# Vector-engine step reordered: attention residual and the LayerNorm statistics that follow it run one step earlier, with one tensor-engine wait widened

A Trainium2 kernel in raw Bass, reviewed for correctness before it was run.

## The reference

~~~python
import numpy as np
import jax
import jax.numpy as jnp
def _softmax(x, axis=-1):
    return jax.nn.softmax(x, axis=axis)
def _gelu(x):
    return jax.nn.gelu(x, approximate=True)
def _silu(x):
    return jax.nn.silu(x)
def _sigmoid(x):
    return jax.nn.sigmoid(x)
def _layernorm(x, axis=-1, eps=1e-05):
    m = jnp.mean(x, axis=axis, keepdims=True)
    v = jnp.var(x, axis=axis, keepdims=True)
    return (x - m) / jnp.sqrt(v + eps)
def _scatter_add(tgt, idx, src, axis=0):
    return tgt.at[idx].add(src)
def _segment_sum(src, seg, n):
    return jax.ops.segment_sum(src, seg, n)
kernel_name = 'mk_lm_tower_d1_tok_ids256_r4_a9478b'
def setup_inputs(seed: int=0):
    np.random.seed(seed)
    _w = jnp.asarray
    def _rec_inputs():
        import jax
        import jax.numpy as jnp
        _rk = jax.random.key(seed)
        x = jax.random.randint(jax.random.fold_in(_rk, 1), (128, 128), 0, 100001, jnp.int32)
        return x
    x = _rec_inputs()
    def _L0_tok_setup():
        import jax, jax.numpy as jnp
        import numpy as np
        NUM_ITEMS = 25000
        D = 64
        FOURIER_DIM = 64
        VISIT_DIM = 24
        RESIDUAL_SCALE = 0.1
        LN_EPS = 1e-05
        def _layer_norm(x, gamma, beta):
            mu = jnp.mean(x, axis=-1, keepdims=True)
            var = jnp.mean(jnp.square(x - mu), axis=-1, keepdims=True)
            return (x - mu) * jax.lax.rsqrt(var + LN_EPS) * gamma + beta
        key = jax.random.key(seed)
        ks = jax.random.split(key, 12)
        item_ids = jax.random.randint(ks[0], (128, 512), 0, NUM_ITEMS + 1)
        emb_table = 0.02 * jax.random.normal(ks[1], (NUM_ITEMS + 1, D), dtype=jnp.float32)
        emb_table = emb_table.at[0].set(0.0)
        geo_table = jax.random.normal(ks[2], (NUM_ITEMS + 1, FOURIER_DIM), dtype=jnp.float32)
        visit_table = jax.random.uniform(ks[3], (NUM_ITEMS + 1, VISIT_DIM), dtype=jnp.float32)
        def xavier(k, fan_in, fan_out):
            lim = np.sqrt(6.0 / (fan_in + fan_out))
            return jax.random.uniform(k, (fan_in, fan_out), jnp.float32, -lim, lim)
        w_item = xavier(ks[4], D, D)
        b_item = jnp.zeros((D,), jnp.float32)
        w_geo = xavier(ks[5], FOURIER_DIM, D)
        b_geo = jnp.zeros((D,), jnp.float32)
        w_visit = xavier(ks[6], VISIT_DIM, D)
        b_visit = jnp.zeros((D,), jnp.float32)
        w_fuse = xavier(ks[7], 3 * D, D)
        b_fuse = jnp.zeros((D,), jnp.float32)
        ln_gamma = jnp.ones((D,), jnp.float32)
        ln_beta = jnp.zeros((D,), jnp.float32)
        return dict(item_ids=item_ids, emb_table=emb_table, geo_table=geo_table, visit_table=visit_table, w_item=w_item, b_item=b_item, w_geo=w_geo, b_geo=b_geo, w_visit=w_visit, b_visit=b_visit, w_fuse=w_fuse, b_fuse=b_fuse, ln_gamma=ln_gamma, ln_beta=ln_beta)
    _L0_tok_all = _L0_tok_setup()
    _L0_tok_in = {k: v for k, v in _L0_tok_all.items() if k in ('emb_table', 'geo_table', 'visit_table', 'w_item', 'b_item', 'w_geo', 'b_geo', 'w_visit', 'b_visit', 'w_fuse', 'b_fuse', 'ln_gamma', 'ln_beta')}
    del _L0_tok_all
    def _L0_attn_setup():
        import jax, jax.numpy as jnp
        import numpy as np
        DIM = 64
        HEADS = 4
        HEAD_DIM = DIM // HEADS
        SCALE = HEAD_DIM ** (-0.5)
        key = jax.random.key(seed)
        ks = jax.random.split(key, 9)
        B, N, C = (2, 1024, DIM)
        x = jax.random.normal(ks[0], (B, N, C), dtype=jnp.float32)
        lim = np.sqrt(6.0 / (C + C)).astype(np.float32)
        def w(k):
            return jax.random.uniform(k, (C, C), dtype=jnp.float32, minval=-lim, maxval=lim)
        return {'x': x, 'Wq': w(ks[1]), 'bq': jnp.zeros((C,), jnp.float32), 'Wk': w(ks[2]), 'bk': jnp.zeros((C,), jnp.float32), 'Wv': w(ks[3]), 'bv': jnp.zeros((C,), jnp.float32), 'Wo': w(ks[4]), 'bo': jnp.zeros((C,), jnp.float32)}
    _L0_attn_all = _L0_attn_setup()
    _L0_attn_in = {k: v for k, v in _L0_attn_all.items() if k in ('Wq', 'bq', 'Wk', 'bk', 'Wv', 'bv', 'Wo', 'bo')}
    del _L0_attn_all
    def _L0_ffn_setup():
        import jax, jax.numpy as jnp
        import numpy as np
        B, S, D = (8, 1024, 64)
        H = 4 * D
        CAPACITY = 0.5
        key = jax.random.key(seed)
        ks = jax.random.split(key, 6)
        x = jax.random.normal(ks[0], (B, S, D), dtype=jnp.float32)
        attention_mask = jnp.zeros((B, 1, 1, S), dtype=jnp.float32)
        wr = jax.random.normal(ks[1], (D, 1), dtype=jnp.float32) * 0.02
        br = jnp.zeros((1,), dtype=jnp.float32)
        w1 = jax.random.normal(ks[2], (D, H), dtype=jnp.float32) * 0.02
        b1 = jnp.zeros((H,), dtype=jnp.float32)
        w2 = jax.random.normal(ks[3], (H, D), dtype=jnp.float32) * 0.02
        b2 = jnp.zeros((D,), dtype=jnp.float32)
        return {'x': x, 'attention_mask': attention_mask, 'wr': wr, 'br': br, 'w1': w1, 'b1': b1, 'w2': w2, 'b2': b2}
    _L0_ffn_all = _L0_ffn_setup()
    _L0_ffn_in = {k: v for k, v in _L0_ffn_all.items() if k in ('attention_mask', 'wr', 'br', 'w1', 'b1', 'w2', 'b2')}
    del _L0_ffn_all
    return {'x': x, 'L0_tok_emb_table': _L0_tok_in['emb_table'], 'L0_tok_geo_table': _L0_tok_in['geo_table'], 'L0_tok_visit_table': _L0_tok_in['visit_table'], 'L0_tok_w_item': _L0_tok_in['w_item'], 'L0_tok_b_item': _L0_tok_in['b_item'], 'L0_tok_w_geo': _L0_tok_in['w_geo'], 'L0_tok_b_geo': _L0_tok_in['b_geo'], 'L0_tok_w_visit': _L0_tok_in['w_visit'], 'L0_tok_b_visit': _L0_tok_in['b_visit'], 'L0_tok_w_fuse': _L0_tok_in['w_fuse'], 'L0_tok_b_fuse': _L0_tok_in['b_fuse'], 'L0_tok_ln_gamma': _L0_tok_in['ln_gamma'], 'L0_tok_ln_beta': _L0_tok_in['ln_beta'], 'L0_attn_Wq': _L0_attn_in['Wq'], 'L0_attn_bq': _L0_attn_in['bq'], 'L0_attn_Wk': _L0_attn_in['Wk'], 'L0_attn_bk': _L0_attn_in['bk'], 'L0_attn_Wv': _L0_attn_in['Wv'], 'L0_attn_bv': _L0_attn_in['bv'], 'L0_attn_Wo': _L0_attn_in['Wo'], 'L0_attn_bo': _L0_attn_in['bo'], 'L0_ffn_attention_mask': _L0_ffn_in['attention_mask'], 'L0_ffn_wr': _L0_ffn_in['wr'], 'L0_ffn_br': _L0_ffn_in['br'], 'L0_ffn_w1': _L0_ffn_in['w1'], 'L0_ffn_b1': _L0_ffn_in['b1'], 'L0_ffn_w2': _L0_ffn_in['w2'], 'L0_ffn_b2': _L0_ffn_in['b2']}
def reference(x, L0_tok_emb_table, L0_tok_geo_table, L0_tok_visit_table, L0_tok_w_item, L0_tok_b_item, L0_tok_w_geo, L0_tok_b_geo, L0_tok_w_visit, L0_tok_b_visit, L0_tok_w_fuse, L0_tok_b_fuse, L0_tok_ln_gamma, L0_tok_ln_beta, L0_attn_Wq, L0_attn_bq, L0_attn_Wk, L0_attn_bk, L0_attn_Wv, L0_attn_bv, L0_attn_Wo, L0_attn_bo, L0_ffn_attention_mask, L0_ffn_wr, L0_ffn_br, L0_ffn_w1, L0_ffn_b1, L0_ffn_w2, L0_ffn_b2):
    import jax
    import jax.numpy as jnp
    def _L0_tok_ref(item_ids, emb_table, geo_table, visit_table, w_item, b_item, w_geo, b_geo, w_visit, b_visit, w_fuse, b_fuse, ln_gamma, ln_beta):
        import jax, jax.numpy as jnp
        import numpy as np
        NUM_ITEMS = 25000
        D = 64
        FOURIER_DIM = 64
        VISIT_DIM = 24
        RESIDUAL_SCALE = 0.1
        LN_EPS = 1e-05
        def _layer_norm(x, gamma, beta):
            mu = jnp.mean(x, axis=-1, keepdims=True)
            var = jnp.mean(jnp.square(x - mu), axis=-1, keepdims=True)
            return (x - mu) * jax.lax.rsqrt(var + LN_EPS) * gamma + beta
        gelu = lambda x: jax.nn.gelu(x, approximate=False)
        safe_ids = jnp.clip(item_ids, 0, emb_table.shape[0] - 1)
        item_emb = emb_table[safe_ids]
        fourier_feat = geo_table[safe_ids]
        visit_feat = visit_table[safe_ids]
        item_h = gelu(item_emb @ w_item + b_item)
        geo_h = gelu(fourier_feat @ w_geo + b_geo)
        visit_h = gelu(visit_feat @ w_visit + b_visit)
        cat = jnp.concatenate([item_h, geo_h, visit_h], axis=-1)
        fused = _layer_norm(gelu(cat @ w_fuse + b_fuse), ln_gamma, ln_beta)
        valid_mask = (item_ids != 0)[..., None].astype(fused.dtype)
        fused = fused * valid_mask
        return item_emb + RESIDUAL_SCALE * fused
    def _L0_attn_ref(x, Wq, bq, Wk, bk, Wv, bv, Wo, bo):
        import jax, jax.numpy as jnp
        import numpy as np
        DIM = 64
        HEADS = 4
        HEAD_DIM = DIM // HEADS
        SCALE = HEAD_DIM ** (-0.5)
        B, N, C = x.shape
        x = jnp.clip(x, -10000.0, 10000.0)
        def heads(t):
            return t.reshape(B, N, HEADS, HEAD_DIM).transpose(0, 2, 1, 3)
        q = heads((x @ Wq.T + bq).astype(jnp.float32))
        k = heads((x @ Wk.T + bk).astype(jnp.float32))
        v = heads((x @ Wv.T + bv).astype(jnp.float32))
        attn = jnp.einsum('bhnd,bhmd->bhnm', q, k) * SCALE
        attn = jax.nn.softmax(attn, axis=-1)
        out = jnp.einsum('bhnm,bhmd->bhnd', attn, v)
        out = out.transpose(0, 2, 1, 3).reshape(B, N, C)
        out = out.astype(jnp.bfloat16).astype(jnp.float32)
        return out @ Wo.T + bo
    def _L0_ffn_ref(x, attention_mask, wr, br, w1, b1, w2, b2):
        import jax, jax.numpy as jnp
        import numpy as np
        B, S, D = (8, 1024, 64)
        H = 4 * D
        CAPACITY = 0.5
        b, s, d = x.shape
        weights = (jnp.einsum('bsd,do->bso', x, wr) + br)[..., 0]
        k = max(1, int(CAPACITY * s))
        kk = k - 1 if k > 1 else 1
        _, idx = jax.lax.top_k(weights, k)
        sel_idx = idx[:, :kk]
        sel = jnp.take_along_axis(x, sel_idx[:, :, None], axis=1)
        h = jax.nn.gelu(jnp.einsum('bkd,dh->bkh', sel, w1) + b1)
        y = jnp.einsum('bkh,hd->bkd', h, w2) + b2
        w_sel = jnp.take_along_axis(weights, sel_idx, axis=1)
        y = y * w_sel[..., None]
        batch_idx = jnp.arange(b)[:, None]
        processed = jnp.zeros_like(x).at[batch_idx, sel_idx].set(y)
        return processed + x
    h = _L0_tok_ref(x, L0_tok_emb_table, L0_tok_geo_table, L0_tok_visit_table, L0_tok_w_item, L0_tok_b_item, L0_tok_w_geo, L0_tok_b_geo, L0_tok_w_visit, L0_tok_b_visit, L0_tok_w_fuse, L0_tok_b_fuse, L0_tok_ln_gamma, L0_tok_ln_beta)
    h = h + _L0_attn_ref(_layernorm(h, axis=-1), L0_attn_Wq, L0_attn_bq, L0_attn_Wk, L0_attn_bk, L0_attn_Wv, L0_attn_bv, L0_attn_Wo, L0_attn_bo)
    h = h + _L0_ffn_ref(_layernorm(h, axis=-1), L0_ffn_attention_mask, L0_ffn_wr, L0_ffn_br, L0_ffn_w1, L0_ffn_b1, L0_ffn_w2, L0_ffn_b2)
    return h
_drawn_inputs = setup_inputs
def setup_inputs(seed=0):
    import zlib
    import numpy as np
    out = dict(_drawn_inputs(seed))
    spreads = {'L0_tok_b_item': (0.0, 0.1),
     'L0_tok_b_geo': (0.0, 0.1),
     'L0_tok_b_visit': (0.0, 0.1),
     'L0_tok_b_fuse': (0.0, 0.1),
     'L0_tok_ln_gamma': (1.0, 0.2),
     'L0_tok_ln_beta': (0.0, 0.1),
     'L0_attn_bq': (0.0, 0.652),
     'L0_attn_bk': (0.0, 0.8),
     'L0_attn_bv': (0.0, 0.1),
     'L0_attn_bo': (0.0, 0.1),
     'L0_ffn_b1': (0.0, 0.8),
     'L0_ffn_b2': (0.0, 0.8)}
    factors = {'L0_tok_w_item': 2.709, 'L0_ffn_wr': 8.0, 'L0_ffn_w1': 8.0, 'L0_ffn_w2': 8.0}
    for name, (base, spread) in spreads.items():
        noise = np.random.default_rng([zlib.crc32(name.encode()), seed]).standard_normal(out[name].shape)
        drawn = base * np.exp(spread * noise) if base else spread * noise
        out[name] = jnp.asarray(drawn.astype(out[name].dtype))
    for name, factor in factors.items():
        out[name] = (out[name] * factor).astype(out[name].dtype)
    return out
~~~

## The kernel before

This version passed the check below.

Parts that the change does not touch are left out, as marked.

~~~python
from contextlib import ExitStack
import concourse.bass as bass
from concourse import mybir
F32 = mybir.dt.float32
F32R = mybir.dt.float32r
BF16 = mybir.dt.bfloat16
I32 = mybir.dt.int32
ALU = mybir.AluOpType
ACT = mybir.ActivationFunctionType
AX = mybir.AxisListType.X
P = 128
D = 64
VD = 24
FEAT = 2 * D + VD
HEADS = 4
HD = D // HEADS
VC = 32
HID = 4 * D
GB = 4
NG = P // GB
GT = GB * P
ROW = P // HEADS
KEEP = P // 2 - 1
LN_EPS = 1e-5
SCALE = HD ** -0.5
LOWEST = -3.0e38
FIRST = 4
TAIL = P - GB * 4
PARTS = ((0, TAIL), (TAIL, P))
DVE_SUMS = ((0, 16), (16, 8), (24, 16), (40, 8), (48, 8), (56, 8), (TAIL, 8), (P - GB, GB))
POOL_SUMS = ((64, 8), (72, 8), (80, 8), (88, 8), (96, 8), (104, 8), (TAIL + 8, 4))
ACT_SCALES = (2, 5)
STORES = "DPDDPDDPPPDPDPD"
SPLIT_ROUNDS = 4
_COLS = [
# ... lines 36 to 45 left out
PACKED = _at
def build(nc, ids, table, packed, out):
    with ExitStack() as ctx:
        def sb(name, shape, dt=F32):
            return ctx.enter_context(nc.sbuf_tensor(name, shape, dt))
        def sem(name):
            return ctx.enter_context(nc.semaphore(name))
# ... lines 53 to 64 left out
        R = sb("R", [P, P, D])
        Y = sb("Y", [P, P, D])
        W = sb("W", [P, P])
        idx = [sb(f"idx{p}", [P, GB], I32) for p in range(2)]
        G = [sb(f"G{p}", [P, GB, FEAT]) for p in range(2)]
# ... lines 70 to 74 left out
        fused = sb("fused", [P, 2 * P])
        st1, st2, st3 = (sb(f"st{n}", [P, GB, 6]) for n in (1, 2, 3))
        mv1, mv2, mv3 = (sb(f"mv{n}", [P, GB, 2]) for n in (1, 2, 3))
        ve1, ve2, ve3 = (sb(f"ve{n}", [P, GB]) for n in (1, 2, 3))
        rs1, rs2, rs3 = (sb(f"rs{n}", [P, GB]) for n in (1, 2, 3))
        rm1 = sb("rm1", [P, GB])
# ... lines 81 to 85 left out
        u0 = sb("u0", [P, GB, D])
        c2 = sb("c2", [P, GB, D])
        x2 = sb("x2", [P, GB, D])
        x2t = sb("x2t", [P, 2 * P])
        q_s = [sb(f"q_s{p}", [P, GT]) for p in range(2)]
        k_s = [sb(f"k_s{p}", [P, GT]) for p in range(2)]
        V = [sb(f"V{p}", [P, GB, HEADS, VC]) for p in range(2)]
# ... lines 93 to 113 left out
        psum = ctx.enter_context(nc.psum_tensor("psum", [P, 8, 512], F32))
# ... lines 115 to 121 left out
        S = {n: sem(n) for n in (
            "idx_ready", "gv_ready", "gt_ready", "vt_ready", "gt_out", "vt_out", "ig_ready",
            "vi_ready",
            "cat_ready", "catv_ready", "fu_ready", "fused_ready", "ft_ready",
            "st1_ready", "mv1_ready", "ve1_ready", "rs1_ready", "rm1_ready", "c1_ready", "t1_ready", "s1_ready", "c2_ready", "c3_ready",
            "u0_ready", "u_ready", "h1_ready", "st2_ready", "mv2_ready",
            "ve2_ready", "rs2_ready", "x2_ready",
            "xt_ready", "x2t_ready", "q_ready", "k_ready", "v_ready",
            "qs_ready", "ks_ready", "v_out",
            "s_ready", "max_ready", "mt_ready", "max_t_ready", "max_row_in", "st_ready",
            "prob_ready", "pv_ready", "pvt_out", "pb_ready", "rsum_ready", "o_ready", "ot_ready", "o_t_ready", "wo_ready",
            "h2_ready", "st3_ready", "mv3_ready", "ve3_ready", "rs3_ready", "x3_ready",
            "xw_ready", "w_ready", "r_ready", "x3t_ready", "x3t_out", "f1_ready",
            "hid_ready", "f2_ready", "y_ready",
        )}
        wT_ready, vector_step, coefT_ready, cT_ready, coef_ready = (
# ... lines 138 to 142 left out
        passed = sem("passed")
        def wait(eng, name, per, g, k=None, alone=False):
            k = per if k is None else k
            if type(g) is int:
                if g < 0:
                    return
                if g >= NG:
                    g, k = NG - 1, per
            eng.wait_ge(S[name], g * per + k)
            if alone and type(g) is not int:
                eng.sem_inc(passed, 1)
        def ends(eng, name, per, g, k=None, alone=False):
            if type(g) is int:
                wait(eng, name, per, g, k, alone)
        def on(g):
            return type(g) is not int or 0 <= g < NG
        def of(tile, g):
            return tile[:, bass.ds(g * GB, GB)]
        def pipeline(eng, step, ahead=2):
            turns = (NG - ahead - FIRST) // 2
            for i in range(-2, FIRST):
                step(i, i % 2, i // 2)
            with eng.Fori(0, turns) as t:
                for odd in range(2):
                    step(t * 2 + (FIRST + odd), odd, t + FIRST // 2)
            for i in range(FIRST + 2 * turns, NG + 2):
                step(i, i % 2, i // 2)
        def late(i):
            return type(i) is int and i >= NG
        def ffn_bank(d):
            return 1 if late(d + 1) else 6
        Q_BANKS, K_BANKS = (3, 4), (1, 2)
        def two_banks(banks, part=0):
# ... lines 176 to 179 left out
        def slot(s):
            at = s % 2 * 2 + s // 2
            return slice(at * P, (at + 1) * P), at
        def wo_bank(e):
            return bank[3] if late(e + 1) else bank[6]
        block = ctx.enter_context(nc.Block())
        @block.sync
        def _(sp):
# ... lines 188 to 201 left out
            for who in STORES:
                if who == "D":
                    sp.wait_ge(summed, n_dve + 1)
                    store(*DVE_SUMS[n_dve])
                    n_dve += 1
                else:
                    sp.wait_ge(pool_summed, n_pool + 1)
                    store(*POOL_SUMS[n_pool])
# ... lines 210 to 212 left out
        def _(pool):
            def fetch(g, par):
                wait(pool, "idx_ready", 1, g, alone=True)
                wait(pool, "gt_ready", 1, g - 2, alone=True)
                wait(pool, "gv_ready", 1, g - 2, alone=True)
                wait(pool, "u_ready", 1, g - 2, alone=True)
                for b in range(GB):
                    pool.indirect_dma_start(
# ... lines 221 to 223 left out
            def rstd(ve, rs, src, dst, g):
                wait(pool, src, 1, g, alone=True)
                pool.tensor_tensor(rs[:, :], ve[:, :], minus_half[:, :], ALU.pow
                                   ).then_inc(S[dst], 1)
            def base(g, par):
                wait(pool, "h1_ready", 1, g - 1, alone=True)
                pool.tensor_tensor(
                    u0[:, :, :], of(valid, g).unsqueeze(2).to_broadcast([P, GB, D]),
                    b_tenth[:, :].unsqueeze(1).to_broadcast([P, GB, D]), ALU.mult
                ).then_inc(S["u0_ready"], 1)
                wait(pool, "u0_ready", 1, g, alone=True)
                pool.tensor_tensor(u[:, :, :], u0[:, :, :], G[par][:, :, 0:D], ALU.add
                                   ).then_inc(S["u_ready"], 1)
            def visit(g, par, g_half):
                pool.wait_ge(gathered[par], g_half * 64 + 64)
                wait(pool, "vt_ready", 1, g - 1, alone=True)
                pool.tensor_copy(gv[:, :, :], G[par][:, :, 2 * D:FEAT]).then_inc(S["gv_ready"], 1)
            pool.wait_ge(ids_ready, 2)
# ... lines 242 to 253 left out
            base(0, 0)
            def add_routed(n):
                first, count = POOL_SUMS[n]
                part = slice(first, first + count)
# ... lines 258 to 260 left out
                pool.wait_ge(pool_scaled, n + 1)
                pool.tensor_tensor(R[:, part, :], R[:, part, :], Y[:, part, :], ALU.add
                                   ).then_inc(pool_summed, 1)
            def step(i, odd, half):
# ... lines 265 to 271 left out
                if on(d):
                    wait(pool, "x3_ready", 1, d, alone=True)
                    wait(pool, "w_ready", 1, d - 1, alone=True)
                    pool.tensor_tensor(xw[:, :, :], x3[:, :, :],
                                       w["wr"].unsqueeze(1).to_broadcast([P, GB, D]), ALU.mult
                                       ).then_inc(S["xw_ready"], 1)
                    pool.tensor_tensor(of(R, d), of(R, d), x3[:, :, :], ALU.add
                                       ).then_inc(S["r_ready"], 1)
                if on(nxt):
                    visit(nxt, 1 - odd, half + 1 + odd)
                    base(nxt, 1 - odd)
                if on(a):
                    rstd(ve2, rs2, "ve2_ready", "rs2_ready", a)
                if type(i) is int and i >= NG - 1:
                    pool.wait_ge(coef_ready, 1)
                    wait(pool, "y_ready", 1, TAIL // GB - 1)
                    last = len(POOL_SUMS) - 1
                    for n in (range(2, last) if i > NG else (i - NG + 1,)):
                        add_routed(n)
            pipeline(pool, step, ahead=3)
            pool.wait_ge(coef_ready, 2)
            wait(pool, "y_ready", 1, NG - 2)
            add_routed(len(POOL_SUMS) - 1)
        @block.scalar
        def _(act):
            def scale_routed(n):
                act.wait_ge(coef_ready, 1)
                wait(act, "y_ready", 1, TAIL // GB - 1)
                first, count = DVE_SUMS[n]
                for q in range(first, first + count):
# ... lines 302 to 305 left out
            def step(i, odd, half):
# ... lines 307 to 323 left out
                if on(a):
                    wait(act, "fu_ready", 1, a)
                    ends(act, "ft_ready", 1, a - 1)
                    act.activation(fused[:, :], bank[6][:, 0:2 * P], ACT.Gelu, bias=w["b_fu"]
                                   ).then_inc(S["fused_ready"], 1)
                if on(b):
                    wait(act, "xt_ready", 1, b)
                    ends(act, "v_ready", 1, b - 1)
                    act.activation(x2t[:, :], bank[4][:, 0:2 * P], ACT.Copy).then_inc(S["x2t_ready"], 1)
                if on(c):
                    wait(act, "mt_ready", 1, c)
                    ends(act, "max_row_in", 16, c - 1)
                    act.activation(max_t[:, :], bank[0][0:GB * HEADS, 0:P], ACT.Copy
                                   ).then_inc(S["max_t_ready"], 1)
# ... lines 338 to 341 left out
                if on(b):
                    wait(act, "q_ready", 2, b)
                    ends(act, "st_ready", HEADS, b - 2)
                    act.activation(by_row(q_s[1 - odd][:, :]), two_banks(Q_BANKS),
                                   ACT.Identity, bias=w["b_q"]).then_inc(S["qs_ready"], 1)
                if late(i):
                    scale_routed(ACT_SCALES[i - NG])
                if on(d):
                    ends(act, "f2_ready", 1, d - 1)
                    for m in range(2):
                        wait(act, "f1_ready", 4, d)
# ... lines 353 to 355 left out
                for h in range(HEADS):
                    if on(c):
                        ends(act, "pv_ready", 1, c - 1)
                        wait(act, "st_ready", HEADS, c, h + 1)
                        act.activation(prob[:, :, h, :],
# ... lines 361 to 364 left out
        def _(dve):
# ... lines 366 to 370 left out
            dve.wait_ge(ids_ready, 2)
            dve.tensor_copy(idx[0][:, :], of(idx_all, 0)).then_inc(S["idx_ready"], 1)
            dve.memset(ones[:, :], 1.0)
            dve.wait_ge(consts_in, 16)
# ... lines 375 to 391 left out
            dve.wait_ge(zeros_ready, 3)
            def stats(src, st, done, g):
                for b in range(GB):
                    last = dve.bn_stats(st[:, b, :], src(b))
                last.then_inc(S[done], 1)
            def moments(st, mv, ve, st_done, mv_done, ve_done, g):
                wait(dve, st_done, 1, g, alone=True)
                for b in range(GB):
                    last = dve.bn_aggr(mv[:, b, :], st[:, b, :])
                last.then_inc(S[mv_done], 1)
                wait(dve, mv_done, 1, g)
                dve.tensor_scalar(ve[:, :], mv[:, :, 1], LN_EPS, None, ALU.add
                                  ).then_inc(S[ve_done], 1)
            def over_features(column):
                return column.unsqueeze(2).to_broadcast([P, GB, D])
            def center(dst, src, mv, done):
                dve.tensor_tensor(dst[:, :, :], src, over_features(mv[:, :, 0]), ALU.subtract
                                  ).then_inc(S[done], 1)
            def scale(dst, src, rs, done):
                dve.tensor_tensor(dst[:, :, :], src[:, :, :], over_features(rs[:, :]), ALU.mult
                                  ).then_inc(S[done], 1)
            def kept(g):
                return lambda s: R[:, bass.ds(g * GB + s, 1), :].rearrange("p b d -> p (b d)")
            ft = bank[5][:, 0:GB * D].rearrange("p (b d) -> p b d", b=GB)
# ... lines 416 to 419 left out
                dve.wait_ge(vector_step, n[0])
            def take_weights(part):
                rows = slice(0, PARTS[part][1] - PARTS[part][0])
                dve.wait_ge(wT_ready, part + 1)
                done(dve.tensor_scalar(wt_rank[rows, :], bank[4 * (1 - part)][rows, 0:P],
                                       w["br"][rows, :], None, ALU.add))
            def rounds(part, r0, r1):
                rows = slice(0, PARTS[part][1] - PARTS[part][0])
                for r in range(r0, r1):
                    src = left if r else wt_rank
                    done(dve.max(top[rows, :], src[rows, :]))
                    done(dve.match_replace(left[rows, :], top[rows, :], src[rows, :], LOWEST))
            def select(part):
                rows = slice(0, PARTS[part][1] - PARTS[part][0])
                done(dve.max(top[rows, :], left[rows, :]))
                least = top[rows, KEEP % 8 - 1:KEEP % 8]
                dve.tensor_scalar(over[rows, :], wt_rank[rows, :], least, None, ALU.is_gt)
                done(dve.tensor_scalar(equal[rows, :], wt_rank[rows, :], least, None,
                                       ALU.is_equal))
                dve.tensor_reduce(room[rows, :], over[rows, :], AX, ALU.add, negate=True)
                done(dve.tensor_tensor_scan(order[rows, :], ones[rows, :],
                                            equal[rows, :], 0.0, ALU.mult, ALU.add))
                done(dve.tensor_scalar(room[rows, :], room[rows, :], float(KEEP), None, ALU.add))
                done(dve.scalar_tensor_tensor(order[rows, :], order[rows, :], room[rows, :],
                                              equal[rows, :], ALU.is_le, ALU.mult))
                done(dve.tensor_tensor(order[rows, :], order[rows, :], over[rows, :], ALU.add))
                dve.tensor_tensor(coef_t[rows, :], order[rows, :], wt_rank[rows, :], ALU.mult
                                  ).then_inc(coefT_ready, 1)
            def take_coef(part):
                dve.wait_ge(cT_ready, part + 1)
                first, end = PARTS[part]
                dve.tensor_copy(coef[:, first:end], bank[4][:, 0:end - first]
                                ).then_inc(coef_ready, 1)
                dve.wait_ge(coef_ready, part + 1)
            def add_routed(n):
                first, count = DVE_SUMS[n]
                part = slice(first, first + count)
                if n in ACT_SCALES:
                    dve.wait_ge(act_scaled, ACT_SCALES.index(n) + 1)
                else:
                    dve.tensor_tensor(Y[:, part, :], Y[:, part, :],
                                      coef[:, part].unsqueeze(2).to_broadcast([P, count, D]),
                                      ALU.mult).then_inc(scaled, 1)
                    dve.wait_ge(scaled, n + 1 - sum(m < n for m in ACT_SCALES))
                dve.tensor_tensor(R[:, part, :], R[:, part, :], Y[:, part, :], ALU.add
                                  ).then_inc(summed, 1)
            def ffn_out(d):
                wait(dve, "f2_ready", 1, d)
                dve.tensor_tensor(
                    of(Y, d), bank[ffn_bank(d) + 1][:, 0:GB * D].rearrange("p (b d) -> p b d", b=GB),
                    w["b2"].unsqueeze(1).to_broadcast([P, GB, D]), ALU.add
                ).then_inc(S["y_ready"], 1)
            def maxima(c, heads):
                for h in heads:
                    wait(dve, "s_ready", HEADS, c, h + 1)
                    dve.tensor_reduce(neg_max[:, GB * h:GB * h + GB],
                                      bank[h].rearrange("p (b k) -> p b k", b=GB),
                                      AX, ALU.max, negate=True).then_inc(S["max_ready"], 1)
            def step(i, odd, half):
                a, b, c, e, d = i + 2, i + 1, i, i - 1, i - 2
                if on(i + 3):
                    dve.tensor_copy(idx[1 - odd][:, :], of(idx_all, i + 3)
                                    ).then_inc(S["idx_ready"], 1)
                if on(d):
                    wait(dve, "wo_ready", 1, d)
                    dve.tensor_tensor(of(R, d), of(R, d),
                                      wo_bank(d)[:, 0:GB * D].rearrange("p (b d) -> p b d", b=GB),
                                      ALU.add).then_inc(S["h2_ready"], 1)
                if on(b):
                    moments(st2, mv2, ve2, "st2_ready", "mv2_ready", "ve2_ready", b)
                    center(c2, of(R, b), mv2, "c2_ready")
                if on(d):
                    wait(dve, "h2_ready", 1, d, alone=True)
                    stats(kept(d), st3, "st3_ready", d)
                if on(c):
                    maxima(c, (0,))
                if on(d):
                    moments(st3, mv3, ve3, "st3_ready", "mv3_ready", "ve3_ready", d)
                    center(c3, of(R, d), mv3, "c3_ready")
                if on(c):
                    maxima(c, (1,))
                if type(i) is int and i == NG - 2:
                    take_weights(0)
                if on(b):
                    wait(dve, "rs2_ready", 1, b)
                    ends(dve, "xt_ready", 1, b - 1)
                    wait(dve, "c2_ready", 1, b)
                    scale(x2, c2, rs2, "x2_ready")
                if on(c):
                    maxima(c, (2, 3))
                if late(i):
                    add_routed(1 if i == NG else 4)
                if on(d):
                    wait(dve, "rs3_ready", 1, d)
                    ends(dve, "r_ready", 1, d - 1)
                    ends(dve, "x3t_ready", 1, d - 1)
                    wait(dve, "c3_ready", 1, d)
                    scale(x3, c3, rs3, "x3_ready")
                if on(e):
                    pv = bank[5][:, :].rearrange("p (b h d) -> p b h d", b=GB, h=HEADS)
                    wait(dve, "pb_ready", 1, e)
                    dve.reciprocal(rsum[:, :, :], pv[:, :, :, HD]).then_inc(S["rsum_ready"], 1)
                    wait(dve, "rsum_ready", 1, e)
                    ends(dve, "ot_ready", 1, e - 1)
                    dve.tensor_tensor(
                        o[:, :, 0:D].rearrange("p b (h d) -> p b h d", h=HEADS), pv[:, :, :, 0:HD],
                        rsum[:, :, :].unsqueeze(3).to_broadcast([P, GB, HEADS, HD]), ALU.mult
                    ).then_inc(S["o_ready"], 1)
                if on(b):
                    wait(dve, "k_ready", 2, b)
                    ends(dve, "st_ready", HEADS, b - 2)
                    dve.tensor_scalar(by_row(k_s[1 - odd][:, :]), two_banks(K_BANKS), w["b_k"],
                                      None, ALU.add).then_inc(S["ks_ready"], 1)
                if on(a):
                    wait(dve, "ft_ready", 1, a, alone=True)
                    stats(lambda s: ft[:, s, :], st1, "st1_ready", a)
                if on(e):
                    wait(dve, "ot_ready", 1, e)
                    dve.tensor_copy(o_t[:, :], bank[0][:, 0:2 * P].bitcast(BF16)
                                    ).then_inc(S["o_t_ready"], 1)
                if on(a):
                    moments(st1, mv1, ve1, "st1_ready", "mv1_ready", "ve1_ready", a)
                    center(c1, ft, mv1, "c1_ready")
                    wait(dve, "c1_ready", 1, a)
                    dve.tensor_tensor(t1[:, :, :], c1[:, :, :],
                                      g_tenth[:, :].unsqueeze(1).to_broadcast([P, GB, D]), ALU.mult
                                      ).then_inc(S["t1_ready"], 1)
                if on(b):
                    wait(dve, "v_ready", 1, b)
                    ends(dve, "pv_ready", 1, b - 2)
                    dve.tensor_tensor(
                        V[1 - odd][:, :, :, 0:HD],
                        bank[4][:, 0:GB * D].rearrange("p (b h d) -> p b h d", b=GB, h=HEADS),
                        w["bv"].rearrange("p (h d) -> p h d", h=HEADS).unsqueeze(1).to_broadcast(
                            [P, GB, HEADS, HD]), ALU.add).then_inc(S["v_out"], 1)
                if on(a):
                    wait(dve, "t1_ready", 1, a, alone=True)
                    ends(dve, "u_ready", 1, a)
                    wait(dve, "rs1_ready", 1, a, alone=True)
                    dve.tensor_tensor(rm1[:, :], rs1[:, :], of(valid, a), ALU.mult
                                      ).then_inc(S["rm1_ready"], 1)
                    wait(dve, "rm1_ready", 1, a, alone=True)
                    scale(s1, t1, rm1, "s1_ready")
                    wait(dve, "s1_ready", 1, a)
                    dve.tensor_tensor(of(R, a), s1[:, :, :], u[:, :, :], ALU.add
                                      ).then_inc(S["h1_ready"], 1)
                if on(a):
                    wait(dve, "h1_ready", 1, a, alone=True)
                    stats(kept(a), st2, "st2_ready", a)
                if on(d):
                    wait(dve, "xw_ready", 1, d)
                    dve.tensor_reduce(of(W, d), xw[:, :, :], AX, ALU.add
                                      ).then_inc(S["w_ready"], 1)
                if type(i) is int and i == NG - 2:
                    rounds(0, 0, SPLIT_ROUNDS)
                if type(i) is int and i == NG - 1:
                    rounds(0, SPLIT_ROUNDS, KEEP // 8)
                    select(0)
                if type(i) is int and i == NG - 1:
                    take_coef(0)
                    wait(dve, "r_ready", 1, TAIL // GB - 1)
                    add_routed(0)
                if on(d) and not late(i):
                    ffn_out(d)
                if type(i) is int and i == NG:
                    add_routed(2)
                    add_routed(3)
            pipeline(dve, step, ahead=3)
            take_weights(1)
            rounds(1, 0, KEEP // 8)
            select(1)
            ffn_out(NG - 2)
            add_routed(5)
            take_coef(1)
            wait(dve, "r_ready", 1, NG - 1)
            add_routed(6)
            ffn_out(NG - 1)
            wait(dve, "y_ready", 1, NG - 1)
            add_routed(7)
        @block.tensor
        def _(pe):
            pe.wait_ge(consts_ready, 1)
            pe.wait_ge(zeros_ready, 3)
            mm = nc.tensor.matmul
            def attention_t(e):
                wait(pe, "o_ready", 1, e)
                wait(pe, "max_t_ready", 1, e + 1)
                for s in range(GB):
                    last = mm(bank[0][:, s * D:(s + 1) * D].bitcast(BF16),
                              o[:, s, :], ident_bf[:, :], start=True, stop=True,
                              is_transpose=True)
                last.then_inc(S["ot_ready"], 1)
            def project(e):
                wait(pe, "o_t_ready", 1, e)
                if late(e + 1):
                    ends(pe, "prob_ready", GB, e)
                else:
                    ends(pe, "hid_ready", 2, e - 1)
                for s in range(GB):
                    for n in range(3):
                        last = mm(wo_bank(e)[:, s * D:(s + 1) * D],
                                  o_t[0:D + 1, s * P:(s + 1) * P], wo_part[0:D + 1, n, :],
                                  start=(n == 0), stop=(n == 2))
                last.then_inc(S["wo_ready"], 1)
            def ffn_second(d):
                wait(pe, "hid_ready", 2, d)
# ... lines 626 to 631 left out
            def weights_t(part):
                first, end = PARTS[part]
                wait(pe, "w_ready", 1, end // GB - 1)
                wait(pe, "v_out", 1, NG - 2 + part)
                mm(bank[4 * (1 - part)][0:end - first, 0:P], W[:, first:end], ident,
                   start=True, stop=True, is_transpose=True).then_inc(wT_ready, 1)
# ... lines 638 to 648 left out
                last.then_inc(S["pv_ready"], 1)
            def values_back(e):
                wait(pe, "pvt_out", 1, e)
                for s in range(GB):
                    last = mm(bank[5][:, s * P:(s + 1) * P], pv_t[:, s * P:(s + 1) * P], ident,
                              start=True, stop=True, is_transpose=True)
                last.then_inc(S["pb_ready"], 1)
            def scores_t(odd, at):
                tok = slice(at * P, (at + 1) * P)
                for h in range(HEADS):
                    rows = slice(ROW * h, ROW * h + ROW)
                    last = mm(bank[h][:, tok], k_s[odd][rows, tok], q_s[odd][rows, tok],
                              start=True, stop=True, tile_position=(ROW * h, 0))
                    if at == GB - 1:
                        last.then_inc(S["st_ready"], 1)
            def step(i, odd, half):
                a, b, c, e, d = i + 2, i + 1, i, i - 1, i - 2
                if type(i) is int and i == NG - 2:
                    weights_t(0)
                if type(i) is int and i == NG + 1:
                    weights_t(1)
                if on(a):
                    pe.wait_ge(gathered[odd], (half + 1) * 64 + 64)
                    wait(pe, "v_out", 1, a - 2)
                    for s in range(GB):
                        last = mm(bank[4][:, s * P:(s + 1) * P], G[odd][:, s, 0:2 * D], ident,
                                  start=True, stop=True, is_transpose=True)
                    last.then_inc(S["gt_ready"], 1)
                if on(a):
                    wait(pe, "gv_ready", 1, a)
                    ends(pe, "c1_ready", 1, a - 1)
                    mm(bank[5][0:GB * VD, 0:P], gv[:, :, :].rearrange("p b d -> p (b d)"), ident,
                       start=True, stop=True, is_transpose=True).then_inc(S["vt_ready"], 1)
                if on(c):
                    wait(pe, "ks_ready", 1, c)
                    wait(pe, "qs_ready", 1, c)
                    wait(pe, "prob_ready", HEADS, c - 1)
                    for at in range(GB):
                        tok = slice(at * P, (at + 1) * P)
                        for h in range(HEADS):
                            rows = slice(ROW * h, ROW * h + ROW)
                            last = mm(bank[h][:, tok], q_s[odd][rows, tok], k_s[odd][rows, tok],
                                      start=True, stop=True, tile_position=(ROW * h, 0))
                            if at == GB - 1:
                                last.then_inc(S["s_ready"], 1)
                if on(a):
                    wait(pe, "gt_out", 1, a)
                    wait(pe, "h2_ready", 1, a - 4)
                    mm(bank[6][:, :], w["w_ig"], ig_in[:, :], start=True, stop=True
                       ).then_inc(S["ig_ready"], 1)
                if on(a):
                    wait(pe, "vt_out", 1, a)
                    ends(pe, "y_ready", 1, a - 5)
                    for n in range(2):
                        last = mm(bank[7][:, n * P:(n + 1) * P],
                                  w["w_vi"][0:GB * VD, n * P:(n + 1) * P], vi_in[0:GB * VD, :],
                                  start=True, stop=True)
                    last.then_inc(S["vi_ready"], 1)
                if on(e):
                    ends(pe, "prob_ready", GB, e)
                    ends(pe, "v_out", 1, e)
                    wait(pe, "vt_out", 1, e + 3)
                    values(odd)
                if on(a):
                    wait(pe, "catv_ready", 1, a)
                    mm(bank[6][:, 0:2 * P], w["w_fv"], catv[:, :], start=True, stop=False)
                    for n, wf in enumerate(("w_fe", "w_fo")):
                        last = mm(bank[6][:, 0:2 * P], w[wf],
                                  cat[:, :].rearrange("p (r s q) -> p s r q", r=2, s=2)[:, n],
                                  start=False, stop=(n == 1))
                    last.then_inc(S["fu_ready"], 1)
                if on(b):
                    wait(pe, "x2_ready", 1, b)
                    ends(pe, "gt_out", 1, b + 1)
                    for j in range(2):
                        last = mm(bank[4][:, j * P:(j + 1) * P],
                                  x2[:, 2 * j:2 * j + 2, :].rearrange("p r d -> p (r d)"),
                                  ident, start=True, stop=True, is_transpose=True)
                    last.then_inc(S["xt_ready"], 1)
                if on(e):
                    values_back(e)
                if on(d):
                    wait(pe, "x3_ready", 1, d)
                    ends(pe, "catv_ready", 1, d + 4)
                    for j in range(2):
                        last = mm(bank[ffn_bank(d) + 1][:, j * P:(j + 1) * P],
                                  x3[:, 2 * j:2 * j + 2, :].rearrange("p r d -> p (r d)"),
                                  ident, start=True, stop=True, is_transpose=True)
                    last.then_inc(S["x3t_ready"], 1)
                if on(c):
                    wait(pe, "max_ready", GB, c)
                    mm(bank[0][:, 0:P], neg_max[:, :], ident, start=True, stop=True,
                       is_transpose=True).then_inc(S["mt_ready"], 1)
                if on(b):
                    wait(pe, "x2t_ready", 1, b)
                    ends(pe, "max_ready", GB, b - 1)
                    for r in range(2):
                        rows = slice(r * D, r * D + D)
                        mm(bank[Q_BANKS[r]][:, 0:2 * P], w["w_q"][rows, :], x2t[rows, :],
                           start=True, stop=True, tile_position=(r * D, 0)
                           ).then_inc(S["q_ready"], 1)
                    for r in range(2):
                        rows = slice(r * D, r * D + D)
                        mm(bank[K_BANKS[r]][:, 0:2 * P], w["w_k"][rows, :], x2t[rows, :],
                           start=True, stop=True, tile_position=(r * D, 0)
                           ).then_inc(S["k_ready"], 1)
                if on(d):
                    wait(pe, "x3t_out", 1, d)
                    ends(pe, "fused_ready", 1, d + 4)
                    for m in range(2):
                        for r in range(2):
# ... lines 760 to 764 left out
                if on(e):
                    attention_t(e)
                if on(e) and late(i):
                    project(e)
                if type(i) is int and i == NG + 1:
                    ffn_second(NG - 2)
                if on(a):
                    wait(pe, "fused_ready", 1, a)
# ... lines 773 to 783 left out
                if on(c):
# ... lines 785 to 788 left out
                    for at in range(GB):
                        if at == GB - 1 and type(c) is int and c == NG - 1:
                            coefficients(0)
                        scores_t(odd, at)
                if on(d) and not late(i):
                    ffn_second(d)
                if on(e) and not late(i):
                    project(e)
            pipeline(pe, step)
            coefficients(1)
            ffn_second(NG - 1)
def kernel(x, L0_tok_emb_table, L0_tok_geo_table, L0_tok_visit_table, L0_tok_w_item,
           L0_tok_b_item, L0_tok_w_geo, L0_tok_b_geo, L0_tok_w_visit, L0_tok_b_visit,
# ... lines 802 to 845 left out
    args = [nc.dram_tensor(n, a.shape, mybir.dt.from_np(a.dtype), kind="ExternalInput").ap()
            for n, a in arrays.items()]
    out = nc.dram_tensor("out", (P, P, D), F32, kind="ExternalOutput").ap()
# ... lines 849 to 852 left out
~~~

## The change

The change shortens the head of each Vector step. The attention residual of a group, the statistics of its third norm, and the moments and centring of the second norm move to the end of the step before, where their inputs are about to arrive. The last group keeps its residual at the start of the final step, because its projection uses another PSUM bank. `scale(x3, ...)` also moves ahead of the last two maxima, so that the FFN branch starts sooner. Since `h2_ready` no longer follows `ffn_out` on the Vector queue, the Tensor engine now waits on `y_ready` in every trip before it reuses bank 7.

~~~diff
--- before.py
+++ after.py
@@ -468,8 +468,13 @@
                 dve.tensor_tensor(
                     of(Y, d), bank[ffn_bank(d) + 1][:, 0:GB * D].rearrange("p (b d) -> p b d", b=GB),
                     w["b2"].unsqueeze(1).to_broadcast([P, GB, D]), ALU.add
                 ).then_inc(S["y_ready"], 1)
+            def residual(d):
+                wait(dve, "wo_ready", 1, d)
+                dve.tensor_tensor(of(R, d), of(R, d),
+                                  wo_bank(d)[:, 0:GB * D].rearrange("p (b d) -> p b d", b=GB),
+                                  ALU.add).then_inc(S["h2_ready"], 1)
             def maxima(c, heads):
                 for h in heads:
                     wait(dve, "s_ready", HEADS, c, h + 1)
                     dve.tensor_reduce(neg_max[:, GB * h:GB * h + GB],
@@ -479,24 +484,17 @@
                 a, b, c, e, d = i + 2, i + 1, i, i - 1, i - 2
                 if on(i + 3):
                     dve.tensor_copy(idx[1 - odd][:, :], of(idx_all, i + 3)
                                     ).then_inc(S["idx_ready"], 1)
-                if on(d):
-                    wait(dve, "wo_ready", 1, d)
-                    dve.tensor_tensor(of(R, d), of(R, d),
-                                      wo_bank(d)[:, 0:GB * D].rearrange("p (b d) -> p b d", b=GB),
-                                      ALU.add).then_inc(S["h2_ready"], 1)
-                if on(b):
-                    moments(st2, mv2, ve2, "st2_ready", "mv2_ready", "ve2_ready", b)
-                    center(c2, of(R, b), mv2, "c2_ready")
-                if on(d):
+                if on(d) and late(i - 1):
+                    residual(d)
                     wait(dve, "h2_ready", 1, d, alone=True)
                     stats(kept(d), st3, "st3_ready", d)
-                if on(c):
-                    maxima(c, (0,))
                 if on(d):
                     moments(st3, mv3, ve3, "st3_ready", "mv3_ready", "ve3_ready", d)
                     center(c3, of(R, d), mv3, "c3_ready")
+                if on(c):
+                    maxima(c, (0,))
                 if on(c):
                     maxima(c, (1,))
                 if type(i) is int and i == NG - 2:
                     take_weights(0)
@@ -504,18 +502,18 @@
                     wait(dve, "rs2_ready", 1, b)
                     ends(dve, "xt_ready", 1, b - 1)
                     wait(dve, "c2_ready", 1, b)
                     scale(x2, c2, rs2, "x2_ready")
-                if on(c):
-                    maxima(c, (2, 3))
-                if late(i):
-                    add_routed(1 if i == NG else 4)
                 if on(d):
                     wait(dve, "rs3_ready", 1, d)
                     ends(dve, "r_ready", 1, d - 1)
                     ends(dve, "x3t_ready", 1, d - 1)
                     wait(dve, "c3_ready", 1, d)
                     scale(x3, c3, rs3, "x3_ready")
+                if on(c):
+                    maxima(c, (2, 3))
+                if late(i):
+                    add_routed(1 if i == NG else 4)
                 if on(e):
                     pv = bank[5][:, :].rearrange("p (b h d) -> p b h d", b=GB, h=HEADS)
                     wait(dve, "pb_ready", 1, e)
                     dve.reciprocal(rsum[:, :, :], pv[:, :, :, HD]).then_inc(S["rsum_ready"], 1)
@@ -565,8 +563,16 @@
                                       ).then_inc(S["h1_ready"], 1)
                 if on(a):
                     wait(dve, "h1_ready", 1, a, alone=True)
                     stats(kept(a), st2, "st2_ready", a)
+                if on(e) and not late(i):
+                    residual(e)
+                if on(a):
+                    moments(st2, mv2, ve2, "st2_ready", "mv2_ready", "ve2_ready", a)
+                    center(c2, of(R, a), mv2, "c2_ready")
+                if on(e) and not late(i):
+                    wait(dve, "h2_ready", 1, e, alone=True)
+                    stats(kept(e), st3, "st3_ready", e)
                 if on(d):
                     wait(dve, "xw_ready", 1, d)
                     dve.tensor_reduce(of(W, d), xw[:, :, :], AX, ALU.add
                                       ).then_inc(S["w_ready"], 1)
@@ -697,9 +703,9 @@
                     mm(bank[6][:, :], w["w_ig"], ig_in[:, :], start=True, stop=True
                        ).then_inc(S["ig_ready"], 1)
                 if on(a):
                     wait(pe, "vt_out", 1, a)
-                    ends(pe, "y_ready", 1, a - 5)
+                    wait(pe, "y_ready", 1, a - 5)
                     for n in range(2):
                         last = mm(bank[7][:, n * P:(n + 1) * P],
                                   w["w_vi"][0:GB * VD, n * P:(n + 1) * P], vi_in[0:GB * VD, :],
                                   start=True, stop=True)
~~~

## The check

The check is the build for the chip, then a run in the instruction-level simulator with its race detector on. The run must end, and the outputs must be finite and agree with the reference within bounds. The ways it can end:

A. it passes
B. a data race: two accesses to the same memory (SBUF, PSUM or DRAM) that nothing orders, a PSUM bank conflict among them
C. a semaphore race: a wait that different increments can meet, or an increment or clear that is not ordered with a wait and can change what the wait sees
D. deadlock or hang: instructions wait on each other for ever, whether the build finds the cycle, the simulator stops, or the run times out
E. NaN or inf turns up in an output or on the way
F. wrong values: finite, but they differ from the reference by more than the check allows
G. a read of memory that was never written or still holds another tile's data, or an access out of bounds
H. the build refuses the kernel: no space, an operand or instruction that the hardware rules do not allow, or a check of the builder such as low-precision accumulation
I. the chip stops the program with an error

## The review, before the run

Index bookkeeping. Group g's residual used to run in step g+2 and now runs as `residual(e)` in step g+1 under `not late(i)`, which covers groups 0 to 30 in steps 1 to 31. Group 31 is taken by `on(d) and late(i - 1)` at i = 33 from `wo_bank(31)`, bank 3. Every group is done once, so the `h2_ready` counts hold. `moments(st2, ..., a)` follows `stats(kept(a), st2, ...)` in the same step, and `scale(x2, c2, ...)` uses the result one step later.

Bank 6. `project(e)` writes it at the end of PE step i and `residual(e)` reads it. While `on(a)` holds, the next writer is `ig`, held by `wait(pe, "h2_ready", 1, a - 4)`, which names the same group. Safe.

Bank 7. `ffn_out(d)` now follows the residual, so `h2_ready` no longer implies it. `wait(pe, "y_ready", 1, a - 5)` replaces the `ends` that vanished inside the loop. Safe.

c2, ve2, rs2. `center(c2, ..., a)` overwrites c2 after `scale(x2, ..., b)` has fed x2t and DVE has waited on `k_ready`. Pool's `rstd(ve2, ..., a)` waits on `ve2_ready`, which is raised after the old rs2 was read. Safe.

x3 reuse. In the loop, `r_ready` d-1 is implied by `rs2_ready` b, which Pool raises after its R add. `x3t_ready` d-1 is implied by the `k_ready` wait of the step before and by the `s_ready` waits of maxima 0 and 1. Both still precede `scale(x3, ...)`. Safe.

st3, mv3, c3. `stats(kept(e), st3, ...)` comes after this step's moments have consumed st3, and `wait(dve, "h2_ready", 1, e, alone=True)` orders it behind the residual. Safe.

Steady-state liveness. In an ordinary step, `residual(e)` needs PE to finish the step. PE needs x2, x3, the maxima, o, o_t, ks and earlier V results, all issued by DVE before the residual. No cycle there.

Unrolled end, least trusted: i = 31 = NG-1. Here e = 30, c = 31, d = 29, and `late(31)` is false, so DVE runs `residual(30)` and waits for `wo_ready` >= 31. PE raises that in `project(30)`, the last item of its step 31.

Before it, PE runs the scores loop with `if at == GB - 1 and type(c) is int and c == NG - 1: coefficients(0)`. PE unrolls steps 30 to 33, so c is an int and the branch is taken.

The body of `coefficients` is not shown. It must transpose `coef_t` into bank 4 for `take_coef`, so it must wait for `coefT_ready` >= 1. Only `select(0)` raises that semaphore.

`select(0)` sits in DVE step 31 under `if type(i) is int and i == NG - 1`, now behind `residual(30)` in program order. The cycle is:

- DVE: `residual(30)` waits for `wo_ready` 31, with `select(0)` queued behind it.
- PE: `coefficients(0)` waits for `coefT_ready` 1, with `project(30)` queued behind it.

Neither queue can skip ahead. ACT, Pool and the later output stores then starve.

The old order escaped this. `residual(30)` opened DVE step 32, after `select(0)`, `take_coef(0)` and `ffn_out(29)`, by which time PE was free to reach `project(30)`. The new guard exempts only i >= 32, whereas the inserted coefficient work already stands in step 31.

Nothing earlier looks able to fail. Shapes, dtypes and arithmetic are unchanged, and no new memory is allocated.

Chances: A 4%, B 5%, C 2%, D 86%, E 0.5%, F 1%, G 0.5%, H 0.5%, I 0.5%.

Forecast: D

## The result

The version deadlocked.

~~~text
DeadlockException: Deadlock detected!
simulate(): machine quiescent with 55 timeline(s) still parked — deadlock:
  core 0 I-2002: parked on SemWait { wait: SyncWait { sync_type: semaphore, id: 160, ant_name: Some("wo_ready"), wait_mode: sem_ge_imm, wait_value: Some(31), wait_reg: None }, receive_overhead_ns: 7 }
  core 0 I-2004: parked on DeviceAcquire { device: Engine { engine: DVE, component: WAIT_STAGE }, role: OTHER, parts: DeviceParts { mask: 65535, mode: 0 } }
  core 0 I-2005: parked on DeviceAcquire { device: Engine { engine: DVE, component: WAIT_STAGE }, role: OTHER, parts: DeviceParts { mask: 65535, mode: 0 } }
  core 0 I-2006: parked on DeviceAcquire { device: Engine { engine: DVE, component: WAIT_STAGE }, role: OTHER, parts: DeviceParts { mask: 65535, mode: 0 } }
  core 0 I-2007: parked on DeviceAcquire { device: Engine { engine: DVE, component: WAIT_STAGE }, role: OTHER, parts: DeviceParts { mask: 65535, mode: 0 } }
  core 0 I-2009: parked on DeviceAcquire { device: Engine { engine: DVE, component: WAIT_STAGE }, role: OTHER, parts: DeviceParts { mask: 65535, mode: 0 } }
  core 0 I-2010: parked on DeviceAcquire { device: Engine { engine: DVE, component: WAIT_STAGE }, role: OTHER, parts: DeviceParts { mask: 65535, mode: 0 } }
  core 0 I-2012: parked on DeviceAcquire { device: Engine { engine: DVE, component: WAIT_STAGE }, role: OTHER, parts: DeviceParts { mask: 65535, mode: 0 } }
  core 0 I-2014: parked on DeviceAcquire { device: Engine { engine: DVE, component: WAIT_STAGE }, role: OTHER, parts: DeviceParts { mask: 65535, mode: 0 } }
  core 0 I-2022: parked on DeviceAcquire { device: Engine { engine: DVE, component: ISSUE_QUEUE }, role: OTHER, parts: DeviceParts { mask: 65535, mode: 0 } }
  core 0 I-3213: parked on DeviceAcquire { device: Engine { engine: PE, component: WAIT_STAGE }, role: OTHER, parts: DeviceParts { mask: 65535, mode: 0 } }
  core 0 I-3213: parked on SemWait { wait: SyncWait { sync_type: semaphore, id: 178, ant_name: Some("coefT_ready"), wait_mode: sem_ge_imm, wait_value: Some(1), wait_reg: None }, receive_overhead_ns: 29 }
  core 0 I-3214: parked on DeviceAcquire { device: Engine { engine: PE, component: WAIT_STAGE }, role: OTHER, parts: DeviceParts { mask: 65535, mode: 0 } }
  core 0 I-3215: parked on DeviceAcquire { device: Engine { engine: PE, component: WAIT_STAGE }, role: OTHER, parts: DeviceParts { mask: 65535, mode: 0 } }
  core 0 I-3216: parked on DeviceAcquire { device: Engine { engine: PE, component: WAIT_STAGE }, role: OTHER, parts: DeviceParts 
~~~

## The repair

A later version passed the same check. Against the failing version:

~~~diff
--- before.py
+++ after.py
@@ -479,19 +479,19 @@
                     wait(dve, "s_ready", HEADS, c, h + 1)
                     dve.tensor_reduce(neg_max[:, GB * h:GB * h + GB],
                                       bank[h].rearrange("p (b k) -> p b k", b=GB),
                                       AX, ALU.max, negate=True).then_inc(S["max_ready"], 1)
             def step(i, odd, half):
                 a, b, c, e, d = i + 2, i + 1, i, i - 1, i - 2
                 if on(i + 3):
                     dve.tensor_copy(idx[1 - odd][:, :], of(idx_all, i + 3)
                                     ).then_inc(S["idx_ready"], 1)
-                if on(d) and late(i - 1):
+                if on(d) and late(i):
                     residual(d)
                     wait(dve, "h2_ready", 1, d, alone=True)
                     stats(kept(d), st3, "st3_ready", d)
                 if on(d):
                     moments(st3, mv3, ve3, "st3_ready", "mv3_ready", "ve3_ready", d)
                     center(c3, of(R, d), mv3, "c3_ready")
                 if on(c):
                     maxima(c, (0,))
                 if on(c):
@@ -558,24 +558,24 @@
                                       ).then_inc(S["rm1_ready"], 1)
                     wait(dve, "rm1_ready", 1, a, alone=True)
                     scale(s1, t1, rm1, "s1_ready")
                     wait(dve, "s1_ready", 1, a)
                     dve.tensor_tensor(of(R, a), s1[:, :, :], u[:, :, :], ALU.add
                                       ).then_inc(S["h1_ready"], 1)
                 if on(a):
                     wait(dve, "h1_ready", 1, a, alone=True)
                     stats(kept(a), st2, "st2_ready", a)
-                if on(e) and not late(i):
+                if on(e) and not late(i + 1):
                     residual(e)
                 if on(a):
                     moments(st2, mv2, ve2, "st2_ready", "mv2_ready", "ve2_ready", a)
                     center(c2, of(R, a), mv2, "c2_ready")
-                if on(e) and not late(i):
+                if on(e) and not late(i + 1):
                     wait(dve, "h2_ready", 1, e, alone=True)
                     stats(kept(e), st3, "st3_ready", e)
                 if on(d):
                     wait(dve, "xw_ready", 1, d)
                     dve.tensor_reduce(of(W, d), xw[:, :, :], AX, ALU.add
                                       ).then_inc(S["w_ready"], 1)
                 if type(i) is int and i == NG - 2:
                     rounds(0, 0, SPLIT_ROUNDS)
                 if type(i) is int and i == NG - 1:
~~~

## Which parts matter

Each of these was run through the same check:

- only the part of the repair at lines 488 to 488 (from `if on(d) and late(i - 1):`) of the failing version: deadlocked, as before
- only the part of the repair at lines 567 to 567 (from `if on(e) and not late(i):`) of the failing version: deadlocked, as before
- only the part of the repair at lines 572 to 572 (from `if on(e) and not late(i):`) of the failing version: deadlocked, as before
- the repair without its part at lines 488 to 488 (from `if on(d) and late(i - 1):`) of the failing version: deadlocked, as before
- the repair without its part at lines 567 to 567 (from `if on(e) and not late(i):`) of the failing version: deadlocked, as before
- the repair without its part at lines 572 to 572 (from `if on(e) and not late(i):`) of the failing version: deadlocked, as before

## Why

The cycle lies between the Vector and Tensor queues in the unrolled step i = 31 (NG − 1, with NG = 32). There e = 30 and c = 31.

**Vector order in step 31.** `if on(e) and not late(i): residual(e)` comes first. `rounds(0, SPLIT_ROUNDS, KEEP // 8)` and `select(0)` come later in the same step. `late(31)` is false, so `residual(30)` runs here. Its `wait(dve, "wo_ready", 1, d)` asks for 30 · 1 + 1 = 31, which is the value in the message: `ant_name: Some("wo_ready")`, `wait_value: Some(31)`. Groups 0 to 29 give only 30 increments. The 31st comes from `project(30)`.

**Tensor order in step 31.** The scores loop comes first and calls `coefficients(0)` at its last pass, because `c == NG - 1` holds and the Tensor engine unrolls steps 30 to 33. `if on(e) and not late(i): project(e)` is the last item of the step. The tool shows the Tensor engine parked on `coefT_ready` at 1. In the printed code only `select` raises that semaphore, and the first raise is `select(0)`.

So the Vector engine holds `coefT_ready` behind its wait for `wo_ready`, and the Tensor engine holds `wo_ready` behind its wait for `coefT_ready`. The other parked instructions printed queue behind these two heads. In the version before, `residual(30)` opened step 32, after `select(0)` and `take_coef(0)`, so the cycle did not exist.

**The repair.** It puts group 30 back at the head of step 32, and all three lines are needed.

- Line 567, `not late(i + 1)`, takes `residual(30)` out of step 31. Without it, the original wait still stands ahead of `select(0)`.
- Line 572 takes the matching `h2_ready` wait and the st3 statistics out of step 31. Without it, the Vector engine would wait for `h2_ready` 31 ahead of `select(0)`, while the residual that raises it stands later in its own queue or nowhere.
- Line 488, `late(i)`, runs group 30 in step 32 as well as group 31 in step 33. Without it, with the other two applied, nobody does group 30's residual or statistics. `moments(st3, ...)` in step 32 would then wait for `st3_ready` 31, with only 30 increments given.

The part runs agree: each line alone deadlocks, and so does the repair with any one line missing. These runs are reported only as deadlocked, so the semaphore that parks each of them is derived from the code above and not shown.

With the three lines, groups 0 to 29 run in steps 1 to 30, and groups 30 and 31 run in steps 32 and 33. This cures the order and does not merely quiet the check.

The rest of the change stayed in the passing version and has no part in the fault. That covers the moved `moments` and `center` of the second norm, the earlier `scale(x3, ...)`, the shifted maxima and the widened `y_ready` wait.

The wait on `coefT_ready` itself is in code left out above. The message proves the wait but not its line. Whether a different cut, such as moving `project(30)` ahead of `coefficients(0)`, would also work was not run.

## On a chip

A chip would hang too: each of the two engines waits for an increment that stands behind the other's wait, and no timing can break that. This rests on the order of the code and on the Trainium skill, "Debugging Trainium Hangs", which names an unsatisfiable set of semaphore waits among the usual causes of a kernel-level hang; no chip run is shown.

## The review in hindsight

The review was right, in letter and in cause. The deciding step was to leave the steady-state loop and evaluate the guards at i = 31: `late(31)` is false, so `residual(30)` stands ahead of `select(0)`, while the Tensor engine meets `coefficients(0)` before `project(30)`.

The body of `coefficients` was left out. The review inferred its wait from the fact that it must consume `coef_t`, and said that the body is not shown. The tool's `coefT_ready` at 1 and `wo_ready` at 31 are the two waits it predicted.

It also explained why the old order was safe, which is the placement the repair restores for group 30. No flaw that bears on the result shows in the review; its "Only `select(0)` raises that semaphore" leaves out `select(1)`, which comes later in the Vector queue. Its findings of safety for bank 7, c2 and x3 concern lines that stayed in the passing version.

## What to carry to other kernels

When work moves one step earlier in a software pipeline, redo the cross-engine order for each unrolled step at the end, because one-off work inserted there can close a cycle that the loop body does not have. Write both queues side by side for that step, and check that no wait stands ahead of an increment without which the other engine cannot reach the increment that releases that wait. A guard that assigns a group to a step usually has partners: here the work, the wait on its result and the complementary guard had to change together, and every partial change deadlocked.
